# A change to a kernel

A Trainium2 kernel in raw Bass. Each change is traced through the code before it is run; then its result is given, and at the end why.

## The inputs

From the reference program:

~~~python
kernel_name = 'mk_gnn_resnorm_d4_gnn_r16_5ad15f'
~~~

The reference program's inputs, by name, type and shape:

~~~text
x: float32 [3125, 128]
src: int32 [103125]
dst: int32 [103125]
edge_weight: float32 [103125]
L0_gnn_Wq: float32 [128, 128]
L0_gnn_bq: float32 [128]
L0_gnn_Wk: float32 [128, 128]
L0_gnn_bk: float32 [128]
L0_gnn_Wv: float32 [128, 128]
L0_gnn_bv: float32 [128]
L0_gnn_Wo: float32 [128, 128]
L0_gnn_bo: float32 [128]
L0_gnn_ln1_g: float32 [128]
L0_gnn_ln1_b: float32 [128]
L0_gnn_W1: float32 [128, 512]
L0_gnn_b1: float32 [512]
L0_gnn_W2: float32 [512, 128]
L0_gnn_b2: float32 [128]
L0_gnn_ln2_g: float32 [128]
L0_gnn_ln2_b: float32 [128]
L1_gnn_W_self: float32 [2, 128, 128]
L1_gnn_b_self: float32 [2, 128]
L1_gnn_W_neigh: float32 [2, 128, 128]
L1_gnn_b_neigh: float32 [2, 128]
L1_gnn_layer_bias: float32 [2, 128]
L1_gnn_W_agg: float32 [128, 128]
L1_gnn_b_agg: float32 [128]
L2_gnn_W1l: float32 [128, 128]
L2_gnn_b1l: float32 [128]
L2_gnn_W1r: float32 [128, 128]
L2_gnn_b1r: float32 [128]
L2_gnn_a1: float32 [4, 32]
L2_gnn_c1: float32 [128]
L2_gnn_g1: float32 [128]
L2_gnn_be1: float32 [128]
L2_gnn_W2l: float32 [128, 128]
L2_gnn_b2l: float32 [128]
L2_gnn_W2r: float32 [128, 128]
L2_gnn_b2r: float32 [128]
L2_gnn_a2: float32 [4, 32]
L2_gnn_c2: float32 [128]
L2_gnn_g2: float32 [128]
L2_gnn_be2: float32 [128]
L2_gnn_W3l: float32 [128, 128]
L2_gnn_b3l: float32 [128]
L2_gnn_W3r: float32 [128, 128]
L2_gnn_b3r: float32 [128]
L2_gnn_a3: float32 [1, 128]
L2_gnn_c3: float32 [128]
L2_gnn_g3: float32 [128]
L2_gnn_be3: float32 [128]
L3_gnn_W: float32 [128, 128]
L3_gnn_b: float32 [128]
L3_gnn_gamma: float32 [128]
L3_gnn_beta: float32 [128]
~~~

## The kernel

This version passes the check below. Parts that the changes do not touch are left out, as marked.

~~~python
from contextlib import ExitStack
import concourse.bass as bass
import concourse.mybir as mybir
F32 = mybir.dt.float32
I32 = mybir.dt.int32
ALU = mybir.AluOpType
ACT = mybir.ActivationFunctionType
X_AXIS = mybir.AxisListType.X
P = 128
N_NODES = 3125
N_EDGES = 103125
D = 128
BLOCKS = -(-N_NODES // P)
GROUP = 4
WIDE = GROUP * D
GROUPS = -(-BLOCKS // GROUP)
BLOCKS_PAD = GROUPS * GROUP
NODES_PAD = BLOCKS_PAD * P
FULL_BLOCKS = N_NODES // P
LAST_NODES = N_NODES - FULL_BLOCKS * P
CHUNKS = -(-N_EDGES // P)
BODY = 16
TURNS = -(-(CHUNKS + BLOCKS - 1) // BODY)
STEPS = TURNS * BODY
STEP_GROUPS = STEPS // GROUP
BODY_GROUPS = BODY // GROUP
HALF = BODY // 2
STEP_COLS = -(-STEPS // P)
STEPS_PAD = STEP_COLS * P
EDGES_PER_ROW = CHUNKS + 2
TABLE_CHUNKS = EDGES_PER_ROW
# ... lines 32 to 37 stand in the diff
PART_COLS = PARTS * EXTRA
PART_WIDE = 128
EXTRA_SPLIT = 10
# ... lines 41 to 47 left out
class Count:
    def __init__(self, sem):
        self.sem, self.base = sem, 0
    def at(self, n):
        return n + self.base
    def advance(self, n):
        self.base += n
class Builder:
    def __init__(self, nc, ctx, ins, out):
        self.nc, self.ctx, self.ins, self.out = nc, ctx, ins, out
        self.counts = {}
        self.names = 0
    def sb(self, ctx, name, shape, dt=F32):
        self.names += 1
        return ctx.enter_context(self.nc.sbuf_tensor(f"{name}_{self.names}", shape, dt))
    def dram(self, name, shape, dt=F32):
        return self.nc.dram_tensor(f"scratch_{name}", shape, dt).ap()
    def fresh(self):
        self.names += 1
        return self.names
    def count(self, name):
        if name not in self.counts:
            self.counts[name] = Count(self.ctx.enter_context(self.nc.semaphore(f"s_{name}")))
        return self.counts[name]
    def bank(self, b):
        return self.ps[:, b * 512:(b + 1) * 512]
class Chain:
    def __init__(self, eng, count):
        self.eng, self.count, self.n = eng, count, 0
    def __call__(self, ins):
        self.n += 1
        ins.then_inc(self.count.sem, 1)
        self.eng.wait_ge(self.count.sem, self.count.at(self.n))
def rows_of(vec, n):
    return bass.AP(tensor=vec.tensor, offset=vec.offset, ap=[[0, P], [1, n]])
def node_rows(table, lo, width):
    return table.rearrange("(b p) w -> p b w", p=P)[:, :, lo:lo + width]
def over_groups(t):
    return t.rearrange("p (k d) -> p k d", d=D)
def node_sweeps(B, steps):
    place, made = {}, {"tensor": 0, "vector": 0, "scalar": 0, "sync": 0}
    for name, eng, after, emit in steps:
# ... lines 90 to 114 left out
def grp(t, g, width=WIDE):
    return t[:, bass.ds(g * width, width)]
def store_step(name, table, lo, src, after):
    return (name, "sync", after, lambda eng, g: eng.dma_start(
        node_rows(table, lo, D)[:, g * GROUP:(g + 1) * GROUP, :], over_groups(grp(src, g))))
# ... lines 120 to 142 left out
def add_step(name, dst, a, b, after, op=ALU.add):
    return (name, "vector", after, lambda eng, g: eng.tensor_tensor(grp(dst, g), grp(a, g), grp(b, g), op))
def scale_heads_step(name, dst, src, factor, heads, after):
    n = GROUP * heads
    def f(eng, g):
        s = grp(factor, g, n).rearrange("p (m o) -> p m o", o=1).to_broadcast([P, n, D // heads])
        return eng.tensor_tensor(grp(dst, g).rearrange("p (m d) -> p m d", m=n),
                                 grp(src, g).rearrange("p (m d) -> p m d", m=n), s, ALU.mult)
    return (name, "vector", after, f)
# ... lines 152 to 154 left out
def layernorm_steps(B, name, dst, src, after, gamma=None, beta=None):
# ... lines 156 to 166 left out
        return eng.activation(grp(rs, g, GROUP), var, ACT.Sqrt, bias=B.eps[:, 0:1])
# ... lines 168 to 177 left out
    def centre(eng, g):
        for k in range(GROUP):
            c, mean, _ = block_of(g, k)
            ins = eng.scalar_tensor_tensor(out=dst[:, c], in0=src[:, c], scalar=mean, in1=gamma[:, :],
                                           op0=ALU.subtract, op1=ALU.mult)
        return ins
    def scale(eng, g):
        for k in range(GROUP):
            c, _, rstd = block_of(g, k)
            ins = eng.scalar_tensor_tensor(out=dst[:, c], in0=dst[:, c], scalar=rstd, in1=beta[:, :],
                                           op0=ALU.mult, op1=ALU.add)
        return ins
    steps = [(name + ".stats", "vector", after, stats),
             (name + ".aggr", "vector", [name + ".stats"], aggregate),
             (name + ".root", "scalar", [name + ".aggr"], root)]
# ... lines 193 to 200 left out
    landed = B.count("load")
    with B.nc.Block() as block:
        @block.sync
        def _(eng):
            for dst, src in pairs:
                eng.dma_start(dst, src, allow_slow_non_contiguous=True).then_inc(landed.sem, 16)
            eng.wait_ge(landed.sem, landed.at(16 * len(pairs)))
# ... lines 208 to 214 left out
        def _(eng):
            for j, (_, src) in enumerate(pairs):
                eng.transpose(B.ps[:, j * 512:j * 512 + D], src, B.ident[:, :]).then_inc(pe.sem, 1)
        @block.scalar
        def _(eng):
            for j, (dst, _) in enumerate(pairs):
                eng.wait_ge(pe.sem, pe.at(j + 1))
                eng.activation(dst, B.ps[:, j * 512:j * 512 + D], ACT.Copy).then_inc(act.sem, 1)
# ... lines 223 to 232 left out
    ve, pe, dma = B.count("edge_ve"), B.count("edge_pe"), B.count("edge_dma")
# ... lines 234 to 240 left out
        before, after = B.sb(ctx, "before", [P, P]), B.sb(ctx, "after", [P, P])
        row_i = B.sb(ctx, "row_i", [P, P], I32)
        row, same, part = (B.sb(ctx, n, [P, P]) for n in ("row", "same", "part"))
        col = {k: B.sb(ctx, "col_" + k, [P, 1], ap.dtype) for k, ap in tab.items()}
        edge_p, key, count, rank, total, later, place = (
            B.sb(ctx, n, [P, 1]) for n in ("edge_p", "key", "count", "rank", "total", "later", "place"))
# ... lines 247 to 252 left out
            def _(eng):
                eng.wait_ge(ve.sem, ve.at(1))
                flat = tab["dst"].tensor
                eng.dma_start(follow[0:P - 1, :], bass.AP(tensor=flat, offset=1, ap=[[EDGES_PER_ROW, P - 1], [1, EDGES_PER_ROW]])
                              ).then_inc(dma.sem, 16)
                eng.dma_start(follow[P - 1:P, 0:EDGES_PER_ROW - 1],
                              bass.AP(tensor=flat, offset=1 + (P - 1) * EDGES_PER_ROW,
                                      ap=[[EDGES_PER_ROW, 1], [1, EDGES_PER_ROW - 1]])).then_inc(dma.sem, 16)
# ... lines 261 to 274 left out
            def _(eng):
                eng.wait_ge(ve.sem, ve.at(3))
                eng.matmul(B.ps[:, 0:1], ones[:, :], n_falls[:, :], start=True, stop=True).then_inc(pe.sem, 1)
# ... lines 278 to 282 left out
        def ts(dst, a, s1, s2, op1, op2=None):
# ... lines 284 to 366 left out
def lay_out_edges(B):
    nc = B.nc
    ins = B.ins
    tab = {k: B.dram("tab_" + k, [TABLE_CHUNKS, P], dt)
           for k, dt in (("src", I32), ("dst", I32), ("w", F32))}
    block_of_step = B.dram("block_of_step", [STEPS_PAD], F32)
    L = STEPS * P
    B.keys = B.dram("keys", [L + 2, 1])
    keys = B.keys.tensor
    flat = {"src": ins["src"], "dst": ins["dst"], "w": ins["edge_weight"]}
    with ExitStack() as ctx:
        full = {k: B.sb(ctx, "full_" + k, [P, EDGES_PER_ROW], F32 if k == "w" else I32) for k in tab}
        dst_f = B.sb(ctx, "dst_f", [P, EDGES_PER_ROW])
        junk = B.sb(ctx, "junk", [P, EDGES_PER_ROW])
# ... lines 381 to 384 left out
        iota_i = B.sb(ctx, "iota_i", [P, P], I32)
        step_i = B.sb(ctx, "step_i", [P, STEP_COLS], I32)
        block_i = B.sb(ctx, "block_i", [P, BLOCKS - 1], I32)
        step_f = B.sb(ctx, "step_f", [P, STEP_COLS])
# ... lines 389 to 392 left out
        chunk_i = B.sb(ctx, "chunk_i", [P, STEP_COLS], I32)
        rows = {k: B.sb(ctx, "rows_" + k, [P, STEP_COLS, P], F32 if k == "w" else I32) for k in tab}
# ... lines 395 to 401 left out
        ones = B.sb(ctx, "ones", [P, P])
        ve, po, pe, dma = (B.count(n) for n in ("edge_ve", "edge_po", "edge_pe", "edge_dma"))
# ... lines 404 to 406 left out
        kept = [B.count(f"kept{q}") for q in range(BODY_GROUPS)]
# ... lines 408 to 421 left out
            def _(eng):
                eng.iota(iota_i[:, :], [[1, P]], base=0, channel_multiplier=0)
                eng.iota(step_i[:, :], [[P, STEP_COLS]], base=0, channel_multiplier=1)
                eng.iota(block_i[:, :], [[1, BLOCKS - 1]], base=1, channel_multiplier=0)
                eng.wait_ge(ve.sem, ve.at(1))
                eng.affine_select(out=B.ident[:, :], in_=B.ident[:, :], compare_op=ALU.not_equal, fill=1.0,
                                  base=0, pattern=[[-1, P]], channel_multiplier=1)
        ve.advance(1)
        with nc.Block() as block:
# ... lines 431 to 464 left out
                link(eng.tensor_copy(dst_f[:, :], full["dst"][:, :]))
# ... lines 466 to 490 left out
            def _(eng):
                eng.wait_ge(ve.sem, ve.at(3 + BLOCKS - 1))
                eng.matmul(B.ps[:, 0:BLOCKS - 1], ones[:, :], below[:, :], start=True, stop=True).then_inc(pe.sem, 1)
# ... lines 494 to 500 left out
        with nc.Block() as block:
            @block.gpsimd
            def _(eng):
# ... lines 504 to 509 left out
                        n += 1
                eng.dma_start(block_of_step.rearrange("(c p) -> p c", p=P), block_f[:, :],
                              allow_slow_non_contiguous=True).then_inc(gat.sem, 16)
# ... lines 513 to 518 stand in the diff
                eng.dma_start(reg_f[:, :], block_of_step.rearrange("(o s) -> o s", o=1)).then_inc(dma.sem, 16)
                eng.wait_ge(ve.sem, ve.at(4))
                for c in range(STEP_COLS):
                    m = min(P, STEPS - c * P)
                    eng.dma_start(bass.AP(tensor=keys, offset=1 + c * P * P, ap=[[P, m], [1, P]]),
                                  key[0:m, c, :]).then_inc(dma.sem, 16)
                eng.wait_ge(dma.sem, dma.at(16 * (1 + STEP_COLS)))
                for c in range(STEP_COLS):
                    m = min(P, STEPS - c * P)
                    eng.dma_start(key_next[0:m, c, :],
                                  bass.AP(tensor=keys, offset=2 + c * P * P, ap=[[P, m], [1, P]])).then_inc(dma.sem, 16)
            @block.vector
            def _(eng):
                link = Chain(eng, ve)
                eng.tensor_copy(src_f[:, :, :], rows["src"][:, :, :])
                eng.memset(key_next[:, :, :], 0.0)
                base = base_f[:, :].rearrange("p (c o) -> p c o", o=1).to_broadcast([P, STEP_COLS, P])
                link(eng.tensor_tensor(local[:, :, :], rows["dst"][:, :, :], base, ALU.subtract))
# ... lines 537 to 539 left out
                eng.wait_ge(dma.sem, dma.at(16 * (1 + 2 * STEP_COLS)))
                link(eng.tensor_tensor(key_next[:, :, :], key[:, :, :], key_next[:, :, :], ALU.not_equal))
                columns = B.columns[:, :].rearrange("p (i c s) -> p i c s", c=2, s=BODY)
# ... lines 543 to 565 left out
            def _(eng):
                for j, t in enumerate((B.edge_src, B.edge_local, B.edge_weight, B.edge_last)):
                    eng.wait_ge(pe.sem, pe.at(j + 1))
                    at = (j % 2) * 1024
                    eng.activation(t[:, :], B.ps[:, at:at + STEPS_PAD], ACT.Copy).then_inc(act.sem, 1)
# ... lines 571 to 578 left out
class ColumnRegisters:
    def __init__(self, B, eng, with_extras=False):
        self.B, self.eng, self.tables = B, eng, 2 if with_extras else 1
        self.regs = [eng.alloc_register(f"column{B.fresh()}") for j in range(self.tables * BODY)]
    def load(self, turn):
        self.eng.load(self.regs, self.B.columns[0:1, bass.ds(turn * (2 * BODY), self.tables * BODY)])
        top = (BLOCKS - 1) * D, COLUMNS - PART_WIDE
        values = [self.eng.snap(r, donate=True, min_val=0, max_val=top[j // BODY]) for j, r in enumerate(self.regs)]
        return values[:BODY], values[BODY:]
    def free(self):
        for r in self.regs:
            self.eng.free_register(r)
def gather_rows(B, eng, slots, table, width, s, sems):
    eng.indirect_dma_start(slots[:, s * width:(s + 1) * width], None, table,
                           bass.IndirectOffsetOnAxis(ap=B.index_ring[:, s:s + 1], axis=0)
                           ).then_inc(sems[s].sem, 16)
# ... lines 595 to 657 stand in the diff
    with ExitStack() as ctx:
        rows = B.sb(ctx, "rows", [P, BODY * width])
        hot = B.sb(ctx, "hot", [P, 2, GROUP, P])
        hot_t = B.sb(ctx, "hot_t", [P, 2, GROUP * P])
        z = B.sb(ctx, "z", [P, 2, WIDE])
        landed = [B.count(f"gather{s}") for s in range(BODY)]
        kept = [B.count(f"kept{q}") for q in range(BODY_GROUPS)]
        index, hot_made, turned, hot_kept, asked, zed = (
            B.count(n) for n in ("index", "hot", "turned", "hot_kept", "asked", "zed"))
        wait_holder = B.count("wait_holder")
# ... lines 668 to 671 left out
        with nc.Block() as block:
            @block.gpsimd
            def _(eng):
                with eng.Fori(0, TURNS) as i:
                    for h in range(2):
                        eng.wait_ge(index.sem, index.at(h + 1) + i * 2)
                        for q in range(2 * h, 2 * h + 2):
                            eng.wait_ge(kept[q].sem, kept[q].at(0) + i * 16)
                            eng.sem_inc(wait_holder.sem, 1)
# ... lines 681 to 770 left out
def segment_softmax(B, heads, scale, logits, extra, with_max):
    nc = B.nc
    slices = min(P // heads, 64)
    R = heads * slices
# ... lines 775 to 793 left out
        stage = B.sb(ctx, "stage", [P, 2, batch * R])
        pe, act, ve, dma, staged = (B.count(n) for n in ("seg_pe", "seg_act", "seg_ve", "seg_dma", "seg_staged"))
# ... lines 796 to 801 left out
            def _(eng):
                for h in range(heads):
                    eng.dma_start(key[h * slices:(h + 1) * slices, :],
                                  bass.AP(tensor=keys, offset=0, ap=[[L, slices], [1, L + 2]])).then_inc(dma.sem, 16)
# ... lines 806 to 920 left out
        hot = B.sb(ctx, "vhot", [P, BODY_GROUPS, GROUP, P])
# ... lines 922 to 925 left out
        loaded = [B.count(f"loaded{q}") for q in range(BODY_GROUPS)]
        mixed, used, hot_made, halved, split = (B.count(n) for n in ("mixed", "used", "vhot", "halved", "split"))
# ... lines 928 to 935 left out
            def _(eng):
                with eng.Fori(0, TURNS) as i:
                    for q in range(BODY_GROUPS):
                        n = i * BODY_GROUPS + q
                        eng.wait_ge(mixed.sem, mixed.at(1) + n)
                        eng.dma_start(vals[:, q, :], B.spool[bass.ds(n * P, P), :]).then_inc(loaded[q].sem, 16)
# ... lines 942 to 1011 left out
    for at, lo, hi in ((EXTRA_AT, 0, EXTRA_SPLIT), (EXTRA_REST_AT, EXTRA_SPLIT, BLOCKS)):
# ... lines 1013 to 1035 left out
def attention_layer(B):
# ... lines 1037 to 1039 left out
    table = B.dram("kv", [NODES_PAD, 2 * D])
    with ExitStack() as ctx:
# ... lines 1042 to 1053 left out
                        steps = transpose_steps(B, "xt", B.x, xt, [])
# ... lines 1055 to 1074 left out
        agg, tr = (B.sb(ctx, n, [P, GROUPS * WIDE]) for n in ("agg", "tr"))
# ... lines 1076 to 1088 left out
        steps = [scale_heads_step("agg", agg, B.ps, inv, heads, [])]
        steps += transpose_steps(B, "aggt", agg, tr, ["agg"])
# ... lines 1091 to 1095 left out
        before = "ht"
# ... lines 1097 to 1100 left out
        steps += [matmul_step("ff", B, [(h1[c], w2[:, c, :]) for c in range(hidden)], [before]),
                  add_row_step("ff_b", tr, B.ps, vec["b2"], ALU.add, ["ff"]),
                  add_step("res2", agg, agg, tr, ["ff_b"])]
# ... lines 1104 to 1117 stand in the diff
        b_out = B.sb(ctx, "b_out", [P, D])
        load(B, [(raw["self0"][:, :], ins["L1_gnn_W_self"][0]), (raw["self1"][:, :], ins["L1_gnn_W_self"][1]),
                 (raw["neigh0"][:, :], ins["L1_gnn_W_neigh"][0]), (raw["neigh1"][:, :], ins["L1_gnn_W_neigh"][1]),
                 (raw["out"][:, :], ins["L1_gnn_W_agg"]), (b_out[:, :], rows_of(ins["L1_gnn_b_agg"], D))]
             + [(bias[l][j][:, :], rows_of(ins["L1_gnn_" + n][l], D))
                for l in range(layers) for j, n in enumerate(("b_self", "b_neigh", "layer_bias"))])
        turn_weights(B, [(wt[k][:, :], raw[k][:, :]) for k in raw])
        vector_work(B, [("vector", lambda e, l=l, j=j: e.tensor_tensor(bias[l][0][:, :], bias[l][0][:, :],
# ... lines 1126 to 1143 stand in the diff
                          add_step("res", B.x, B.x, agg, ["o"])]
                steps += layernorm_steps(B, "x", B.x, B.x, ["res"])
            node_sweeps(B, steps)
            cur = h
def gatv2_layers(B):
    table = B.dram("gat", [NODES_PAD, D])
    with ExitStack() as ctx:
# ... lines 1151 to 1154 left out
        for layer, wt in weights.items():
# ... lines 1156 to 1159 left out
        for layer, heads in ((1, 4), (2, 4), (3, 1)):
            wt = weights[layer]
            cur = B.x if layer == 1 else h
            with ExitStack() as lctx:
                own = B.sb(lctx, "own", [P, BLOCKS_PAD * heads])
                with ExitStack() as tctx:
                    tr, z = (B.sb(tctx, n, [P, GROUPS * WIDE]) for n in ("gat_tr", "gat_z"))
                    steps = transpose_steps(B, "xt", cur, tr, [])
# ... lines 1168 to 1186 left out
                top, tot, new, we, ws = (B.sb(lctx, n, [P, BLOCKS_PAD * heads]) for n in ("top", "tot", "new", "we", "ws"))
# ... lines 1188 to 1212 left out
                steps += [("h", "scalar", ["ln"], lambda eng, g: eng.activation(grp(h, g), grp(h, g), ACT.Relu))]
                if layer == 3:
                    steps += [add_step("res", B.x, B.x, h, ["h"])]
# ... lines 1216 to 1234 stand in the diff
        steps += [add_step("res", a, a, B.x, ["ln"])]
        steps += layernorm_steps(B, "x", B.x, a, ["res"])
        node_sweeps(B, steps)
    store(B, [(B.out[0:FULL_BLOCKS * P, :].rearrange("(b p) d -> p b d", p=P), over_groups(B.x[:, 0:FULL_BLOCKS * D])),
              (B.out[FULL_BLOCKS * P:N_NODES, :], B.x[0:LAST_NODES, FULL_BLOCKS * D:(FULL_BLOCKS + 1) * D])])
def build(nc, ins, out):
    with ExitStack() as ctx:
        B = Builder(nc, ctx, ins, out)
        B.ps = ctx.enter_context(nc.psum_tensor("sums", [P, 8 * 512], F32))
        B.x = B.sb(ctx, "x", [P, GROUPS * WIDE])
        B.ident = B.sb(ctx, "ident", [P, P])
        B.zeros = B.sb(ctx, "zeros", [P, 512], mybir.dt.bfloat16)
        B.iota = B.sb(ctx, "iota", [P, P])
        B.eps = B.sb(ctx, "eps", [P, 1])
        B.edge_src, B.edge_local, B.edge_weight, B.edge_last = (
            B.sb(ctx, n, [P, STEPS_PAD]) for n in ("edge_src", "edge_local", "edge_weight", "edge_last"))
        B.index_ring = B.sb(ctx, "index_ring", [P, BODY], I32)
        B.columns = B.sb(ctx, "columns", [1, STEPS * 2], mybir.dt.uint16)
        B.ln_stats = B.sb(ctx, "ln_stats", [P, BLOCKS_PAD * 6])
        B.ln_mean_var = B.sb(ctx, "ln_mean_var", [P, BLOCKS_PAD * 2])
        B.ln_rstd = B.sb(ctx, "ln_rstd", [P, BLOCKS_PAD])
        B.degree, B.degree_1, B.inv_degree, B.root_degree = (
# ... lines 1257 to 1264 stand in the diff
        normalised_gcn_layer(B)
def kernel(**inputs):
    import numpy as np
# ... lines 1268 to 1279 left out
~~~

## The check

Each version is built for the chip and then run in the instruction-level simulator with its race detector on. The run must end, and the outputs must be finite and agree with the reference within bounds. A version can fail by a data race, a semaphore race, a deadlock, NaN or inf, wrong values, a read of memory that it has not written, or a refusal by the build. The simulator fills memory that was never written with NaN and refuses most reads of bytes that still belong to an earlier tile.

## Change 1, to the kernel above

~~~diff
--- before.py
+++ after.py
@@ -32,6 +32,20 @@
 FULL_ROWS = N_EDGES // EDGES_PER_ROW
 LAST_EDGES = N_EDGES - FULL_ROWS * EDGES_PER_ROW
 NO_NODE = 2 * 4096
+WIN = 8
+WINDOWS = BLOCKS * P // WIN
+BLOCK_WINDOWS = P // WIN
+SPAN = BLOCKS * WIN
+A_GROUP = 6
+A_TURN = 2 * A_GROUP
+A_TURNS = 104
+A_STEPS = A_TURNS * A_TURN
+A_COLS = -(-(A_STEPS + A_GROUP) // P)
+A_PAD = A_COLS * P
+TARGETS = -(-WINDOWS // P)
+A_SLOTS = 8
+A_WIDE = BLOCKS * P
+assert CHUNKS + WINDOWS - 1 <= A_STEPS and A_TURN <= BLOCK_WINDOWS
 EXTRA = 9
 COLUMNS = 8 * 512
 PARTS = 3
@@ -513,6 +527,7 @@
                 n += 1
                 eng.wait_ge(gat.sem, gat.at(16 * n))
         gat.advance(16 * (3 * STEP_COLS + 1))
+        B.tab = tab
         with nc.Block() as block:
             @block.sync
             def _(eng):
@@ -595,63 +610,363 @@
 def clear_sums(B, eng):
     for b in range(8):
         eng.matmul(B.bank(b), B.zeros[:, 0:P], B.zeros[:, :], start=True, stop=True, skip_group_check=True)
-def gcn_pass(B, table):
+class AdjacencySteps:
+    def __init__(self, B, ctx):
+        self.lo, self.at, self.w = (B.sb(ctx, n, [P, A_PAD]) for n in ("adj_lo", "adj_at", "adj_w"))
+        self.iota = B.sb(ctx, "adj_iota", [P, SPAN])
+        u16 = mybir.dt.uint16
+        self.pe_table = B.sb(ctx, "adj_pe_table", [1, 2 * A_STEPS], u16)
+        self.evac_table = B.sb(ctx, "adj_evac_table", [1, 2 * A_STEPS], u16)
+        self.need_table = B.sb(ctx, "adj_need_table", [1, A_TURNS], u16)
+        self.end_table = B.sb(ctx, "adj_end_table", [1, BLOCKS], u16)
+def lay_out_adjacency(B, A):
+    nc = B.nc
+    ve, po, pe, dma, act = (B.count(n) for n in ("adj_ve", "adj_po", "adj_pe", "adj_dma", "adj_act"))
+    found = [B.count(f"adj_found{c}") for c in range(TARGETS)]
+    picked = [B.count(f"adj_picked{k}") for k in range(3)]
+    table_rows = {k: bass.AP(tensor=B.tab[k].tensor, offset=0, ap=[[EDGES_PER_ROW, P], [1, EDGES_PER_ROW]])
+                  for k in ("dst",)}
+    with ExitStack() as ctx:
+        first_i = B.sb(ctx, "first_i", [P, 1], I32)
+        first = B.sb(ctx, "first", [P, 1])
+        ones = B.sb(ctx, "a_ones", [P, P])
+        diag = B.sb(ctx, "diag", [P, A_COLS, P])
+        target_i = B.sb(ctx, "target_i", [P, TARGETS], I32)
+        window_i = B.sb(ctx, "window_i", [P, TARGETS], I32)
+        step_i = B.sb(ctx, "a_step_i", [P, A_COLS], I32)
+        iota_i = B.sb(ctx, "a_iota_i", [P, SPAN], I32)
+        target, window_no, row_f, start_f = (B.sb(ctx, n, [P, TARGETS]) for n in ("target", "window_no", "row_f", "start_f"))
+        row_i, start_i = (B.sb(ctx, n, [P, TARGETS], I32) for n in ("a_row_i", "a_start_i"))
+        hay = B.sb(ctx, "hay", [P, TARGETS, EDGES_PER_ROW], I32)
+        junk = B.sb(ctx, "a_junk", [P, EDGES_PER_ROW])
+        bounds = B.sb(ctx, "bounds", [P, TARGETS * P])
+        step_f, window, chunk = (B.sb(ctx, n, [P, A_COLS]) for n in ("a_step_f", "a_window", "a_chunk"))
+        chunk_i = B.sb(ctx, "a_chunk_i", [P, A_COLS], I32)
+        rows = {k: B.sb(ctx, "a_rows_" + k, [P, A_COLS, P], F32 if k == "w" else I32) for k in B.tab}
+        hi_i, lo_i = (B.sb(ctx, n, [P, A_COLS, P], I32) for n in ("hi_i", "lo_i"))
+        at, lo, dst = (B.sb(ctx, n, [P, A_COLS, P]) for n in ("a_at", "a_lo", "a_dst"))
+        w_row, last, fin, tmp = (B.sb(ctx, n, [1, A_PAD]) for n in ("w_row", "w_last", "w_fin", "w_tmp"))
+        spare_i = B.sb(ctx, "spare_i", [1, A_STEPS], I32)
+        spare = B.sb(ctx, "spare", [1, A_STEPS])
+        w_int, fin_int, part_int = (B.sb(ctx, n, [1, A_PAD], I32) for n in ("w_int", "fin_int", "part_int"))
+        with nc.Block() as block:
+            @block.sync
+            def _(eng):
+                eng.dma_start(first_i[:, :], table_rows["dst"][:, 0:1], allow_slow_non_contiguous=True).then_inc(dma.sem, 16)
+                eng.wait_ge(dma.sem, dma.at(16))
+            @block.gpsimd
+            def _(eng):
+                eng.iota(target_i[:, :], [[WIN * P, TARGETS]], base=0, channel_multiplier=WIN)
+                eng.iota(window_i[:, :], [[P, TARGETS]], base=0, channel_multiplier=1)
+                eng.iota(step_i[:, :], [[P, A_COLS]], base=0, channel_multiplier=1)
+                eng.iota(spare_i[:, :], [[0, A_TURNS], [WIN, A_TURN]], base=2 * A_WIDE, channel_multiplier=0)
+                eng.iota(iota_i[:, :], [[1, SPAN]], base=0, channel_multiplier=0).then_inc(po.sem, 1)
+                for c in range(TARGETS):
+                    eng.wait_ge(ve.sem, ve.at(2 + TARGETS + 2))
+                    eng.indirect_dma_start(hay[:, c, :], None, table_rows["dst"],
+                                           bass.IndirectOffsetOnAxis(ap=row_i[:, c:c + 1], axis=0)).then_inc(found[c].sem, 16)
+                for c in range(TARGETS):
+                    eng.wait_ge(found[c].sem, found[c].at(16))
+            @block.vector
+            def _(eng):
+                link = Chain(eng, ve)
+                eng.memset(ones[:, :], 1.0)
+                eng.wait_ge(po.sem, po.at(1))
+                eng.tensor_copy(target[:, :], target_i[:, :])
+                eng.tensor_copy(window_no[:, :], window_i[:, :])
+                eng.tensor_copy(step_f[:, :], step_i[:, :])
+                eng.tensor_copy(spare[:, :], spare_i[:, :])
+                eng.tensor_copy(A.iota[:, :], iota_i[:, :])
+                eng.wait_ge(dma.sem, dma.at(16))
+                link(eng.tensor_copy(first[:, :], first_i[:, :]))
+                link(eng.tensor_scalar(diag[:, 0, :], B.ident[:, :], first[:, 0:1], None, ALU.mult))
+                eng.wait_ge(pe.sem, pe.at(1))
+                for c in range(TARGETS):
+                    link(eng.tensor_scalar(junk[:, 0:P], B.ps[:, 0:P], target[:, c:c + 1], 0.0, ALU.is_lt, ALU.add,
+                                           accum_out=row_f[:, c:c + 1]))
+                link(eng.tensor_scalar(row_f[:, :], row_f[:, :], -1.0, 0.0, ALU.add, ALU.max))
+                link(eng.tensor_copy(row_i[:, :], row_f[:, :]))
+                link(eng.tensor_scalar(row_f[:, :], row_f[:, :], float(EDGES_PER_ROW), None, ALU.mult))
+                for c in range(TARGETS):
+                    eng.wait_ge(found[c].sem, found[c].at(16))
+                    link(eng.tensor_scalar(junk[:, :], hay[:, c, :], target[:, c:c + 1], 0.0, ALU.is_lt, ALU.add,
+                                           accum_out=start_f[:, c:c + 1]))
+                link(eng.tensor_tensor(start_f[:, :], start_f[:, :], row_f[:, :], ALU.add))
+                link(eng.tensor_copy(start_i[:, :], start_f[:, :]))
+                link(eng.tensor_scalar(start_i[:, :], start_i[:, :], 7, None, ALU.arith_shift_right))
+                link(eng.tensor_copy(start_f[:, :], start_i[:, :]))
+                link(eng.tensor_tensor(start_f[:, :], start_f[:, :], window_no[:, :], ALU.add))
+                for c in range(TARGETS):
+                    ins = eng.tensor_scalar(diag[:, c, :], B.ident[:, :], start_f[:, c:c + 1], None, ALU.mult)
+                link(ins)
+                eng.wait_ge(pe.sem, pe.at(2))
+                link(eng.tensor_copy(bounds[:, :], B.ps[:, 512:512 + TARGETS * P]))
+                for c in range(A_COLS):
+                    link(eng.tensor_scalar(junk[:, 0:WINDOWS - 1], bounds[:, 1:WINDOWS], step_f[:, c:c + 1], 0.0,
+                                           ALU.is_le, ALU.add, accum_out=window[:, c:c + 1]))
+                link(eng.tensor_tensor(chunk[:, :], step_f[:, :], window[:, :], ALU.subtract))
+                link(eng.tensor_scalar(chunk[:, :], chunk[:, :], float(TABLE_CHUNKS - 1), None, ALU.min))
+                link(eng.tensor_copy(chunk_i[:, :], chunk[:, :]))
+            @block.tensor
+            def _(eng):
+                eng.wait_ge(ve.sem, ve.at(2))
+                eng.matmul(B.ps[:, 0:P], ones[:, :], diag[:, 0, :], start=True, stop=True).then_inc(pe.sem, 1)
+                eng.wait_ge(ve.sem, ve.at(2 + TARGETS + 3 + TARGETS + 6))
+                eng.matmul(B.ps[:, 512:512 + TARGETS * P], ones[:, :], diag[:, 0:TARGETS, :], start=True, stop=True
+                           ).then_inc(pe.sem, 1)
+        ve.advance(2 + TARGETS + 3 + TARGETS + 6 + 1 + A_COLS + 3)
+        po.advance(1)
+        pe.advance(2)
+        dma.advance(16)
+        for c in found:
+            c.advance(16)
+        turned_at = 29
+        with nc.Block() as block:
+            @block.gpsimd
+            def _(eng):
+                for j, k in enumerate(("src", "dst", "w")):
+                    for c in range(A_COLS):
+                        eng.indirect_dma_start(rows[k][:, c, :], None, B.tab[k][:, :],
+                                               bass.IndirectOffsetOnAxis(ap=chunk_i[:, c:c + 1], axis=0)
+                                               ).then_inc(picked[j].sem, 16)
+                for j in range(3):
+                    eng.wait_ge(picked[j].sem, picked[j].at(16 * A_COLS))
+            @block.vector
+            def _(eng):
+                link = Chain(eng, ve)
+                for c in range(A_COLS):
+                    ins = eng.tensor_scalar(diag[:, c, :], B.ident[:, :], window[:, c:c + 1], None, ALU.mult)
+                link(ins)
+                link(eng.tensor_scalar(window[:, :], window[:, :], float(WIN), None, ALU.mult))
+                eng.wait_ge(pe.sem, pe.at(1))
+                link(eng.tensor_copy(w_row[:, :], B.ps[0:1, 0:A_PAD]))
+                eng.tensor_copy(w_int[:, :], w_row[:, :])
+                link(eng.memset(last[:, :], 1.0))
+                link(eng.tensor_tensor(last[:, 0:A_STEPS - 1], w_row[:, 1:A_STEPS], w_row[:, 0:A_STEPS - 1], ALU.not_equal))
+                link(eng.tensor_tensor(fin[:, :], w_row[:, :], last[:, :], ALU.add))
+                link(eng.tensor_scalar(fin[:, :], fin[:, :], -1.0, None, ALU.add))
+                link(eng.tensor_copy(fin_int[:, :], fin[:, :]))
+                pe_table = A.pe_table[:, :].rearrange("p (i c s) -> p i c s", c=2, s=A_TURN)
+                evac_table = A.evac_table[:, :].rearrange("p (i c s) -> p i c s", c=2, s=A_TURN)
+                def by_turn(t):
+                    return t[:, 0:A_STEPS].rearrange("p (i s) -> p i s", s=A_TURN)
+                link(eng.tensor_scalar(part_int[:, :], w_int[:, :], A_SLOTS - 1, None, ALU.bitwise_and))
+                link(eng.tensor_scalar(pe_table[:, :, 0, :], by_turn(part_int), 512.0, None, ALU.mult))
+                link(eng.tensor_scalar(part_int[:, :], w_int[:, :], 1, None, ALU.add))
+                link(eng.tensor_scalar(part_int[:, :], part_int[:, :], A_SLOTS - 1, None, ALU.bitwise_and))
+                link(eng.tensor_scalar(pe_table[:, :, 1, :], by_turn(part_int), 512.0, None, ALU.mult))
+                link(eng.tensor_scalar(part_int[:, :], fin_int[:, :], A_SLOTS - 1, None, ALU.bitwise_and))
+                link(eng.tensor_scalar(evac_table[:, :, 0, :], by_turn(part_int), 512.0, None, ALU.mult))
+                link(eng.tensor_scalar(part_int[:, :], fin_int[:, :], BLOCK_WINDOWS - 1, None, ALU.bitwise_and))
+                link(eng.tensor_scalar(tmp[:, :], part_int[:, :], float(WIN), None, ALU.mult))
+                link(eng.tensor_scalar(part_int[:, :], fin_int[:, :], BLOCK_WINDOWS, None, ALU.bitwise_and))
+                link(eng.tensor_scalar(fin[:, :], part_int[:, :], float(A_WIDE // BLOCK_WINDOWS), None, ALU.mult))
+                link(eng.tensor_tensor(tmp[:, :], tmp[:, :], fin[:, :], ALU.add))
+                link(eng.tensor_tensor(tmp[:, 0:A_STEPS], tmp[:, 0:A_STEPS], spare[:, :], ALU.subtract))
+                link(eng.tensor_tensor(tmp[:, :], tmp[:, :], last[:, :], ALU.mult))
+                link(eng.tensor_tensor(evac_table[:, :, 1, :], by_turn(tmp), by_turn(spare), ALU.add))
+                link(eng.tensor_scalar(part_int[:, :], w_int[:, :], 4, None, ALU.arith_shift_right))
+                link(eng.tensor_scalar(A.need_table[:, :], by_turn(part_int)[:, :, A_TURN - 1], 1.0, None, ALU.add))
+                link(eng.memset(A.end_table[:, :], A_STEPS))
+                link(eng.tensor_copy(A.end_table[:, 0:BLOCKS - 1],
+                                     bounds[0:1, 0:BLOCKS * BLOCK_WINDOWS].rearrange("p (k j) -> p k j", j=BLOCK_WINDOWS)[:, 1:BLOCKS, 0]))
+                eng.wait_ge(picked[0].sem, picked[0].at(16 * A_COLS))
+                eng.tensor_scalar(lo_i[:, :, :], rows["src"][:, :, :], P - 1, None, ALU.bitwise_and)
+                link(eng.tensor_scalar(hi_i[:, :, :], rows["src"][:, :, :], 7, None, ALU.arith_shift_right))
+                link(eng.tensor_copy(lo[:, :, :], lo_i[:, :, :]))
+                eng.tensor_scalar(at[:, :, :], hi_i[:, :, :], float(WIN), None, ALU.mult)
+                eng.wait_ge(picked[1].sem, picked[1].at(16 * A_COLS))
+                link(eng.tensor_tensor(dst[:, :, :], rows["dst"][:, :, :], window[:, :].rearrange(
+                    "p (c o) -> p c o", o=1).to_broadcast([P, A_COLS, P]), ALU.subtract))
+                link(eng.tensor_scalar(dst[:, :, :], dst[:, :, :], -0.5, WIN - 0.5, ALU.max, ALU.min))
+                link(eng.tensor_tensor(at[:, :, :], at[:, :, :], dst[:, :, :], ALU.add))
+            @block.tensor
+            def _(eng):
+                eng.wait_ge(ve.sem, ve.at(1))
+                for c in range(0, A_COLS, 4):
+                    n = min(4, A_COLS - c)
+                    ins = eng.matmul(B.ps[:, c * P:(c + n) * P], ones[:, :], diag[:, c:c + n, :], start=True, stop=True)
+                ins.then_inc(pe.sem, 1)
+                eng.wait_ge(ve.sem, ve.at(turned_at))
+                for c in range(A_COLS):
+                    ins = eng.transpose(B.ps[:, 2048 + c * P:2048 + (c + 1) * P], lo[:, c, :], B.ident[:, :])
+                ins.then_inc(pe.sem, 1)
+                eng.wait_ge(ve.sem, ve.at(turned_at + 3))
+                for c in range(A_COLS):
+                    ins = eng.transpose(B.ps[:, c * P:(c + 1) * P], at[:, c, :], B.ident[:, :])
+                ins.then_inc(pe.sem, 1)
+                eng.wait_ge(picked[2].sem, picked[2].at(16 * A_COLS))
+                eng.wait_ge(act.sem, act.at(1))
+                for c in range(A_COLS):
+                    ins = eng.transpose(B.ps[:, 2048 + c * P:2048 + (c + 1) * P], rows["w"][:, c, :], B.ident[:, :])
+                ins.then_inc(pe.sem, 1)
+            @block.scalar
+            def _(eng):
+                for j, (t, base) in enumerate(((A.lo, 2048), (A.at, 0), (A.w, 2048))):
+                    eng.wait_ge(pe.sem, pe.at(j + 2))
+                    eng.activation(t[:, :], B.ps[:, base:base + A_PAD], ACT.Copy).then_inc(act.sem, 1)
+        ve.advance(turned_at + 3)
+        pe.advance(4)
+        act.advance(3)
+        for c in picked:
+            c.advance(16 * A_COLS)
+def build_adjacency(B):
     nc = B.nc
     with ExitStack() as ctx:
-        rows = B.sb(ctx, "gcn_rows", [P, BODY * D])
-        hot = B.sb(ctx, "gcn_hot", [P, BODY, P])
-        landed = [B.count(f"gather{s}") for s in range(BODY)]
-        index, hot_made, used = (B.count(n) for n in ("index", "hot", "used"))
-        wait_holder = B.count("wait_holder")
+        A = AdjacencySteps(B, ctx)
+        lay_out_adjacency(B, A)
+        lo = B.sb(ctx, "lo_hot", [P, 2, A_GROUP, P])
+        at = B.sb(ctx, "at_hot", [P, 2, A_GROUP, SPAN])
+        stage = B.sb(ctx, "stage", [P, 3 * A_WIDE + P])
+        hots, weighed, summed, copied, room, kept = (
+            B.count("adj_" + n) for n in ("hots", "weighed", "summed", "copied", "room", "kept"))
+        def steps_of(t, n):
+            return t[:, bass.ds(n * A_GROUP, A_GROUP)].rearrange("p (k o) -> p k o", o=1)
+        def load_table(eng, regs, table, i, top):
+            eng.load(regs, table[0:1, bass.ds(i * (2 * A_TURN), 2 * A_TURN)])
+            values = [eng.snap(r, donate=True, min_val=0, max_val=top[j // A_TURN]) for j, r in enumerate(regs)]
+            return values[:A_TURN], values[A_TURN:]
         with nc.Block() as block:
+            @block.vector
+            def _(eng):
+                def make(n, slot):
+                    eng.wait_ge(summed.sem, summed.at(A_GROUP) + n * A_GROUP)
+                    eng.tensor_tensor(at[:, slot, :, :],
+                                      A.iota[:, :].rearrange("p (o n) -> p o n", o=1).to_broadcast([P, A_GROUP, SPAN]),
+                                      steps_of(A.at, n).to_broadcast([P, A_GROUP, SPAN]), ALU.is_equal)
+                    eng.tensor_tensor(lo[:, slot, :, :],
+                                      B.iota[:, :].rearrange("p (o n) -> p o n", o=1).to_broadcast([P, A_GROUP, P]),
+                                      steps_of(A.lo, n).to_broadcast([P, A_GROUP, P]), ALU.is_equal).then_inc(hots.sem, 1)
+                make(0, 0)
+                with eng.Fori(0, A_TURNS) as i:
+                    for g in range(2):
+                        make(i * 2 + (g + 1), (g + 1) % 2)
             @block.scalar
             def _(eng):
-                with eng.Fori(0, TURNS) as i:
-                    for h in range(2):
-                        eng.wait_ge(used.sem, used.at(h + 1) + i * 2)
-                        eng.activation(B.index_ring[:, h * HALF:(h + 1) * HALF],
-                                       B.edge_src[:, bass.ds(i * BODY + h * HALF, HALF)], ACT.Copy
-                                       ).then_inc(index.sem, 1)
-            @block.gpsimd
-            def _(eng):
-                with eng.Fori(0, TURNS) as i:
-                    for h in range(2):
-                        eng.wait_ge(index.sem, index.at(h + 1) + i * 2)
-                        eng.sem_inc(wait_holder.sem, 1)
-                        for s in range(h * HALF, (h + 1) * HALF):
-                            gather_rows(B, eng, rows, table, D, s, landed)
+                def weigh(n, slot):
+                    eng.wait_ge(hots.sem, hots.at(1) + n)
+                    for k in range(A_GROUP):
+                        ins = eng.activation(lo[:, slot, k, :], lo[:, slot, k, :], ACT.Copy,
+                                             scale=A.w[:, bass.ds(n * A_GROUP + k, 1)])
+                    ins.then_inc(weighed.sem, 1)
+                regs = [eng.alloc_register(f"evac{B.fresh()}") for j in range(2 * A_TURN)]
+                need = eng.alloc_register(f"need{B.fresh()}")
+                weigh(0, 0)
+                with eng.Fori(0, A_TURNS) as i:
+                    read, write = load_table(eng, regs, A.evac_table, i, ((A_SLOTS - 1) * 512, 2 * A_WIDE + (A_TURN - 1) * WIN))
+                    eng.load(need, A.need_table[0:1, bass.ds(i, 1)])
+                    eng.wait_ge(room.sem, eng.snap(need, min_val=1, max_val=BLOCKS) + room.at(0))
+                    for g in range(2):
+                        weigh(i * 2 + (g + 1), (g + 1) % 2)
+                        for k in range(A_GROUP):
+                            j = g * A_GROUP + k
+                            eng.wait_ge(summed.sem, summed.at(2 * A_GROUP + j + 1) + i * A_TURN)
+                            eng.activation(stage[:, bass.ds(write[j], A_WIDE)].rearrange("p (h d) -> p h d", d=P)[:, :, 0:WIN],
+                                           B.ps[:, bass.ds(read[j], SPAN)].rearrange("p (h d) -> p h d", d=WIN),
+                                           ACT.Copy).then_inc(copied.sem, 1)
+                for r in regs + [need]:
+                    eng.free_register(r)
+            @block.tensor
+            def _(eng):
+                eng.sem_inc(summed.sem, 2 * A_GROUP)
+                eng.sem_inc(copied.sem, A_SLOTS)
+                clear_sums(B, eng)
+                regs = [eng.alloc_register(f"slot{B.fresh()}") for j in range(2 * A_TURN)]
+                with eng.Fori(0, A_TURNS) as i:
+                    here, after = load_table(eng, regs, A.pe_table, i, ((A_SLOTS - 1) * 512,) * 2)
+                    for g in range(2):
+                        eng.wait_ge(hots.sem, hots.at(g + 1) + i * 2)
+                        eng.wait_ge(weighed.sem, weighed.at(g + 1) + i * 2)
+                        for k in range(A_GROUP):
+                            j = g * A_GROUP + k
+                            eng.wait_ge(copied.sem, copied.at(3 + j) + i * A_TURN)
+                            eng.matmul(B.ps[:, bass.ds(after[j], SPAN)], B.zeros[:, 0:P], B.zeros[:, 0:SPAN],
+                                       start=True, stop=True, skip_group_check=True)
+                            ins = eng.matmul(B.ps[:, bass.ds(here[j], SPAN)], lo[:, g, k, :], at[:, g, k, :],
+                                             start=False, stop=True, skip_group_check=True)
+                            ins.then_inc(summed.sem, 1)
+                for r in regs:
+                    eng.free_register(r)
+            @block.sync
+            def _(eng):
+                eng.sem_inc(room.sem, 2)
+                end = eng.alloc_register(f"end{B.fresh()}")
+                with eng.Fori(0, BLOCKS) as b:
+                    eng.load(end, A.end_table[0:1, bass.ds(b, 1)])
+                    eng.wait_ge(copied.sem, eng.snap(end, min_val=1, max_val=A_STEPS) + copied.at(A_SLOTS))
+                    eng.dma_start(B.adj[bass.ds(b * P, P), :], stage[:, bass.ds((b % 2) * A_WIDE, A_WIDE)]).then_inc(kept.sem, 16)
+                    eng.wait_ge(kept.sem, kept.at(16) + b * 16)
+                    eng.sem_inc(room.sem, 1)
+                eng.free_register(end)
+        hots.advance(2 * A_TURNS + 1)
+        weighed.advance(2 * A_TURNS + 1)
+        summed.advance(A_STEPS + 2 * A_GROUP)
+        copied.advance(A_STEPS + A_SLOTS)
+        room.advance(BLOCKS + 2)
+        kept.advance(16 * BLOCKS)
+def node_rows_of(B, dst, scratch, per_node):
+    nc = B.nc
+    ve, pe, act = B.count("rows_ve"), B.count("rows_pe"), B.count("rows_act")
+    with ExitStack() as ctx:
+        ones = B.sb(ctx, "row_ones", [P, P])
+        with nc.Block() as block:
             @block.vector
             def _(eng):
-                with eng.Fori(0, TURNS) as i:
-                    for h in range(2):
-                        eng.wait_ge(used.sem, used.at(h + 1) + i * 2)
-                        for s in range(h * HALF, (h + 1) * HALF):
-                            t = i * BODY + s
-                            ins = eng.tensor_scalar(hot[:, s, :], B.iota[:, :], B.edge_local[:, bass.ds(t, 1)],
-                                                    B.edge_weight[:, bass.ds(t, 1)], ALU.is_equal, ALU.mult)
-                        ins.then_inc(hot_made.sem, 1)
+                eng.memset(ones[:, :], 1.0)
+                for g in range(GROUPS):
+                    eng.tensor_tensor(over_groups(grp(scratch, g)),
+                                      B.ident[:, :].rearrange("p (o n) -> p o n", o=1).to_broadcast([P, GROUP, P]),
+                                      per_node[:, g * GROUP:(g + 1) * GROUP].rearrange("p (k o) -> p k o", o=1).to_broadcast([P, GROUP, P]),
+                                      ALU.mult).then_inc(ve.sem, 1)
             @block.tensor
             def _(eng):
-                eng.sem_inc(used.sem, 2)
-                clear_sums(B, eng)
-                columns = ColumnRegisters(B, eng)
-                with eng.Fori(0, TURNS) as i:
-                    sum_at, _ = columns.load(i)
-                    for h in range(2):
-                        eng.wait_ge(hot_made.sem, hot_made.at(h + 1) + i * 2)
-                        for k in range(HALF):
-                            s = h * HALF + k
-                            eng.wait_ge(landed[s].sem, landed[s].at(16) + i * 16)
-                            ins = eng.matmul(B.ps[:, bass.ds(sum_at[s], D)], hot[:, s, :],
-                                             rows[:, s * D:(s + 1) * D], start=False, stop=True,
-                                             skip_group_check=True)
-                        ins.then_inc(used.sem, 1)
-                columns.free()
-        for c in landed:
-            c.advance(16 * TURNS)
-        index.advance(2 * TURNS)
-        hot_made.advance(2 * TURNS)
-        used.advance(2 * TURNS + 2)
+                for g in range(GROUPS):
+                    eng.wait_ge(ve.sem, ve.at(g + 1))
+                    eng.matmul(B.bank(g), ones[:, :], grp(scratch, g), start=True, stop=True).then_inc(pe.sem, 1)
+            @block.scalar
+            def _(eng):
+                for g in range(GROUPS):
+                    eng.wait_ge(pe.sem, pe.at(g + 1))
+                    eng.activation(grp(dst, g), B.bank(g), ACT.Copy).then_inc(act.sem, 1)
+        ve.advance(GROUPS)
+        pe.advance(GROUPS)
+        act.advance(GROUPS)
+HI_PIECE = 5
+PIECES = BLOCKS // HI_PIECE
+RING = 4
+def adjacency_pass(B, x):
+    nc = B.nc
+    with ExitStack() as ctx:
+        piece = B.sb(ctx, "piece", [P, RING, GROUP, HI_PIECE, P])
+        loaded = [B.count(f"piece{r}") for r in range(RING)]
+        used = B.count("piece_used")
+        order = [(g, c) for g in range(GROUPS) for c in range(PIECES)]
+        adj = B.adj.rearrange("(b p) (h d) -> p b h d", p=P, d=P)
+        def width(g):
+            return min(GROUP, BLOCKS - g * GROUP)
+        with nc.Block() as block:
+            @block.sync
+            def _(eng):
+                for n, (g, c) in enumerate(order):
+                    if n >= RING:
+                        eng.wait_ge(used.sem, used.at(n - RING + 1))
+                    eng.dma_start(piece[:, n % RING, 0:width(g), :, :],
+                                  adj[:, g * GROUP:g * GROUP + width(g), c * HI_PIECE:(c + 1) * HI_PIECE, :]
+                                  ).then_inc(loaded[n % RING].sem, 16)
+            @block.tensor
+            def _(eng):
+                eng.matmul(B.bank(GROUPS - 1), B.zeros[:, 0:P], B.zeros[:, :], start=True, stop=True, skip_group_check=True)
+                for n, (g, c) in enumerate(order):
+                    eng.wait_ge(loaded[n % RING].sem, loaded[n % RING].at(16 * (n // RING + 1)))
+                    for h in range(HI_PIECE):
+                        b = c * HI_PIECE + h
+                        ins = eng.matmul(B.ps[:, g * WIDE:g * WIDE + width(g) * P], x[:, b * D:(b + 1) * D],
+                                         piece[:, n % RING, 0:width(g), h, :],
+                                         start=(b == 0 and g < GROUPS - 1), stop=(b == BLOCKS - 1), skip_group_check=True)
+                    ins.then_inc(used.sem, 1)
+        for r in range(RING):
+            loaded[r].advance(16 * len(range(r, len(order), RING)))
+        used.advance(len(order))
 def score_pass(B, table, width, heads, queries, att, logits):
     nc = B.nc
     dim = D // heads
@@ -1104,14 +1419,12 @@
         steps += layernorm_steps(B, "ln2", agg, agg, ["res2"], vec["ln2_g"], vec["ln2_b"])
         steps += [add_step("res3", B.x, B.x, agg, ["ln2"])]
         steps += layernorm_steps(B, "x", B.x, B.x, ["res3"])
-        steps += [store_step("store", B.gcn_table, 0, B.x, ["x"])]
         node_sweeps(B, steps)
 def gcn_layers(B):
     ins = B.ins
     layers = 2
-    table = B.gcn_table
     with ExitStack() as ctx:
-        h, agg, tr, trx = (B.sb(ctx, n, [P, GROUPS * WIDE]) for n in ("h", "gagg", "gtr", "gtrx"))
+        h, agg, tr, trx, inv_row = (B.sb(ctx, n, [P, GROUPS * WIDE]) for n in ("h", "gagg", "gtr", "gtrx", "inv_row"))
         raw = {k: B.sb(ctx, k, [P, D]) for k in ("self0", "self1", "neigh0", "neigh1", "out")}
         wt = {k: B.sb(ctx, k + "_t", [P, D]) for k in raw}
         bias = {l: [B.sb(ctx, f"bias{l}{j}", [P, D]) for j in range(3)] for l in range(layers)}
@@ -1126,18 +1439,16 @@
                                                                        bias[l][j][:, :], ALU.add))
                         for l in range(layers) for j in (1, 2)])
         cur = B.x
+        node_rows_of(B, inv_row, tr, B.inv_degree)
         for l in range(layers):
-            gcn_pass(B, table)
-            steps = [add_step("sum", agg, B.ps, cur, []),
-                     scale_heads_step("mean", agg, agg, B.inv_degree, 1, ["sum"])]
-            steps += transpose_steps(B, "aggt", agg, tr, ["mean"])
-            steps += transpose_steps(B, "xt", cur, trx, ["aggt"])
-            steps += [matmul_step("mm", B, [(trx, wt[f"self{l}"][:, :]), (tr, wt[f"neigh{l}"][:, :])], ["aggt", "xt"]),
+            node_sweeps(B, transpose_steps(B, "xt", cur, trx, []))
+            adjacency_pass(B, cur)
+            steps = [add_step("sum", agg, B.ps, trx, []),
+                     add_step("mean", tr, agg, inv_row, ["sum"], ALU.mult)]
+            steps += [matmul_step("mm", B, [(trx, wt[f"self{l}"][:, :]), (tr, wt[f"neigh{l}"][:, :])], ["mean"]),
                       add_row_step("pre", agg, B.ps, bias[l][0], ALU.add, ["mm"]),
                       leaky_step("h", h, agg, ["pre"])]
-            if l < layers - 1:
-                steps += [store_step("store", table, 0, h, ["h"])]
-            else:
+            if l == layers - 1:
                 steps += transpose_steps(B, "ht", h, tr, ["h"])
                 steps += [matmul_step("mm2", B, [(tr, wt["out"][:, :])], ["ht"]),
                           add_row_step("o", agg, B.ps, b_out, ALU.add, ["mm2"]),
@@ -1216,19 +1527,18 @@
                     steps += layernorm_steps(B, "x", B.x, B.x, ["res"])
                 node_sweeps(B, steps)
 def normalised_gcn_layer(B):
-    table = B.dram("norm", [NODES_PAD, D])
     ins = B.ins
     with ExitStack() as ctx:
-        a, tr = (B.sb(ctx, n, [P, GROUPS * WIDE]) for n in ("na", "ntr"))
+        a, tr, root_row = (B.sb(ctx, n, [P, GROUPS * WIDE]) for n in ("na", "ntr", "root_row"))
         wt = {n: B.sb(ctx, "n_" + n, [P, D]) for n in ("W", "b", "gamma", "beta")}
         load(B, [(wt["W"][:, :], ins["L3_gnn_W"])]
              + [(wt[n][:, :], rows_of(ins["L3_gnn_" + n], D)) for n in ("b", "gamma", "beta")])
-        node_sweeps(B, [scale_heads_step("s", a, B.x, B.root_degree, 1, []), store_step("store", table, 0, a, ["s"])])
-        gcn_pass(B, table)
-        steps = [scale_heads_step("s", a, B.ps, B.root_degree, 1, []),
-                 add_step("sum", a, a, B.x, ["s"])]
-        steps += transpose_steps(B, "t", a, tr, ["sum"])
-        steps += [matmul_step("mm", B, [(tr, wt["W"][:, :])], ["t"]),
+        node_rows_of(B, root_row, tr, B.root_degree)
+        node_sweeps(B, [scale_heads_step("s", a, B.x, B.root_degree, 1, [])] + transpose_steps(B, "t", B.x, tr, []))
+        adjacency_pass(B, a)
+        steps = [add_step("s", a, B.ps, root_row, [], ALU.mult),
+                 add_step("sum", tr, a, tr, ["s"]),
+                 matmul_step("mm", B, [(tr, wt["W"][:, :])], ["sum"]),
                   add_row_step("b", a, B.ps, wt["b"], ALU.add, ["mm"]),
                   ("gelu", "scalar", ["b"], lambda eng, g: eng.activation(grp(a, g), grp(a, g), ACT.Gelu))]
         steps += layernorm_steps(B, "ln", a, a, ["gelu"], wt["gamma"], wt["beta"])
@@ -1257,8 +1567,9 @@
             B.sb(ctx, n, [P, BLOCKS_PAD]) for n in ("degree", "degree_1", "inv_degree", "root_degree"))
         B.extra_sums = B.sb(ctx, "extra_sums", [P, BLOCKS_PAD, EXTRA])
         B.spool = B.dram("spool", [STEP_GROUPS * P, WIDE])
-        B.gcn_table = B.dram("gcn", [NODES_PAD, D])
+        B.adj = B.dram("adj", [BLOCKS * P, A_WIDE])
         lay_out_edges(B)
+        build_adjacency(B)
         attention_layer(B)
         gcn_layers(B)
         gatv2_layers(B)
~~~

### Trace

1. Hunks in order.
   - Constants: windows of 8 nodes, 12-step turns, 8 PSUM slots.
   - `B.tab = tab` keeps the sorted DRAM tables.
   - `gcn_pass` goes. `AdjacencySteps`, `lay_out_adjacency`, `build_adjacency` (new `adj_*` semaphores, all banks, `stage`), `node_rows_of` and `adjacency_pass` (`piece`, banks 0-6) arrive.
   - The attention layer loses its table store.
   - `gcn_layers` and `normalised_gcn_layer` work on transposed sums with `inv_row` or `root_row`.
   - `build` adds `B.adj` and the call.

2. Constants. BLOCKS 25, GROUPS 7, CHUNKS 806, EDGES_PER_ROW 808. WINDOWS 400, SPAN 200, A_STEPS 1248, A_COLS 10, A_PAD 1280, TARGETS 4, A_WIDE 3200. The assert asks 806+399=1205 ≤ 1248 and 12 ≤ 16; both hold.

3. Space in the largest new scope. Persistent tensors take about 37 KiB and `AdjacencySteps` about 26 KiB. The layout scratch (`hay` 12.6, `rows` 15, integer and float cubes 25, single-row tensors 44 and the rest) is near 109 KiB. The total is about 172 KiB of about 208. `gcn_layers` with `piece` (40 KiB) is near 155 KiB.

4. First layout block, vector count. Links: `first` 1, `diag` 2, four counts to 6, clamp 7, `row_i` 8, scaled `row_f` 9, four `hay` counts 13, five start operations 18, `diag` 19, `bounds` 20, ten windows 30, three chunk operations 33. Pool waits for `2 + TARGETS + 2` = 8, when `row_i` exists. The second matmul waits for 19. The advance is 19+1+10+3 = 33.

5. Is the search right? `row_f` counts rows whose first dst is below the target, less one. The count inside that row plus 808·row is the first edge with dst ≥ target. `bounds[W] = (start>>7)+W`, so bounds rise by at least 1 and every window has a step. Steps of W cover chunks start(W)>>7 to start(W+1)>>7. Does the table need full dst order? `edge_last` comes from `key` against `key_next` per edge, and the segment work relies on it; the ordering code itself is left out.
   Tail: step 1247 gives chunk 848, clamped to 807, which lies wholly past edge 103125. With dst 8192 the clamp yields 7.5, so `at` is fractional and matches no `iota`. Edges below the window give -0.5, likewise no match. Are the pad rows so filled? The fill is left out, though `NO_NODE` is made for it.

6. Second layout block. Links: `diag` 1, window 2, `w_row` 3, memset 4, `last` 5, `fin` 6 and 7, `fin_int` 8, PE table 9-13, evac table 14-23, need 24-25, end 26-27, `hi_i` 28, `lo` 29. This equals `turned_at = 29`, and `at` is finished at 32. Does the transpose of `at` into columns 0-1279 overtake the `w_row` read? It waits for 32 and that read is link 3. The third transpose reuses columns 2048-3327 only after `act.at(1)`. ScalarE waits for pe 2, 3, 4, matching the four increments. The w gather is awaited through `picked[2]` at 160, the full count of ten DMAs on one semaphore, so no partial-count hazard arises.

7. Evacuation table. For a last step, `fin` = w and the address is 8·(w&15) + (w&16)·200, giving 0 or 3200 plus the window offset. For other steps `last`=0 and the address is the spare, 6400+8j. The maximum is 6488+3200 = 9688 ≤ 9728. At step 0 without last, `fin_int` = -1, and -1&7 = 7: is bank 7 written? `clear_sums` writes all eight banks before the first matmul, whose completion ScalarE awaits.

8. PSUM ring. PE step n waits `copied` ≥ 3+n with 8 given at the start, so copies 0..n-6 are done and n-5..n-1 may run. Windows grow by at most one per step, so an outstanding copy reads a window at least w-6 for a non-last step, at least w-5 for a last one, and below w in either case. PE clears w+1 and adds into w. The distance from w+1 down to w-6 is 7, never 8, so no bank is shared: for w=100 the clear goes to bank 5 and the reads touch at most banks 6, 7, 0, 1, 2, 3; the add goes to bank 4. Reads of the current window wait for its last step.
   `has_written`: the Trainium skill's PSUM page says a first matmul clears a whole bank's bits and a later one adds where a bit is set. Each clear writes 200 columns and sets them before window w+1 starts; repeated clears hit only the coming window. Window 0 uses the initial clear.

9. Hot ring. `make(n)` waits 6+6n with 12 given: groups through n-2 are summed. The last call, n=208, reads columns 1248-1253 of 1280 and waits 1254, reachable since the total is 1260. `weigh(n)` waits n+1; PE group n waits n+1 of both. Hots and weighed end at 209, matching the advances.
   Cycle? `weigh(n+1)` needs group n-1 summed. Its last step 6n-1 needs copies 0..6n-7, and ScalarE has already issued those through 6n-1. No cycle.

10. Stage and store. `need` is block+1 of the turn's last step; `room` starts at 2, so block b requires b-1 stores, through b-2. A 12-step turn cannot contain steps of b-2 and b, because a block has at least 16 steps. Sync waits `copied` ≥ 8+end, where end is `bounds[16(b+1)]` and 1248 for block 24. Could those 8 be met by ScalarE alone? Its first copy waits on `summed` from a matmul behind the tensor queue's `sem_inc`, so both parties are ordered. Each store is awaited before `room` rises. All 16 windows of a block fill 25×8 columns each, hence every byte of the half is written.

11. `adjacency_pass`. There are 35 pieces; slot n%4 reloads after `used` ≥ n-3, when piece n-4 is consumed. Loads per slot are 9, 9, 9, 8, the advances given. Layout: `adj` row is dst block and src low, columns src block and dst low. Thus x block times piece yields [D, dst], transposed as the consumers expect. Banks 0-5 start at b=0. Bank 6 is 128 wide, so it is cleared whole first, then accumulated with start false over set bits; the full 512-column read in `add_step` is defined.
   The load has four written dims, with h and d contiguous. The Trainium skill does not give a dimension limit, so that remains a small build risk. So do the 3-D moving operand against a 2-D output and the per-partition `scale` on Copy; the latter agrees with the ScalarE page, which allows pointer scale.

12. Row factors. `node_rows_of` multiplies ident by per-node values and sums over partitions, so an inf pad would poison a block. Padded `inv_degree` was already multiplied into `agg` before PE transposes; its formula is left out. Degree plus one would be finite. Counts 1..7 match on all three engines. Padded x rows now enter a contraction with zero weights and must also be finite; their fill is left out, and layernorm adds eps before its root.

13. Layer algebra. (A·x + x)·inv in transposed form matches the old sum and mean. `trx` is made before h is overwritten. `mm` rewrites bank g only after `mean` or `sum`, hence after the PSUM read. In the last layer ps·root + xᵀ matches the old formula. No visible reader of `B.gcn_table` remains.

14. Weighing. No fault is established. The riskiest access is the clear of slot w+1 beside outstanding evacuations; `eng.wait_ge(copied.sem, copied.at(3 + j) + i * A_TURN)` closes it with one slot spare. Residual risk lies in operand forms at build and in unseen pad values. The forecast is a pass.

Verdict before the run: it passes the check (chance of passing: 80 in 100).

### Result

The version passed the check. It also gave the right result on a Trainium2 chip.

## Why change 1 passed

A near version failed with a data race:

~~~text
RaceCondition: Single-core race (core 0)
WRITE(stage_124) without proper synchronization with prior op WRITE(stage_124) which is Activation instruction #20, but this WRITE is only synchronized with Activation instructions through #13.
Prior Instruction I-1338 : ACT Activation out=[dt.float32@stage_124_set:R[Activation_tmp_1336][[9600, 128], [128, 25], [1, 8]]] in=[dt.float32@sums_set:R[Activation_tmp_1332][[4096, 128], [1, 200]], 0, 1, 0] func=ActivationFunctionType.Copy  update:S[s_adj_copied]++1
[cut]
~~~

From that version to this one (the hunks that bear on the fault; 5 others are left out):

~~~diff
--- before.py
+++ after.py
@@ -647,4 +647,6 @@
         at, lo, dst = (B.sb(ctx, n, [P, A_COLS, P]) for n in ("a_at", "a_lo", "a_dst"))
         w_row, last, fin, tmp = (B.sb(ctx, n, [1, A_PAD]) for n in ("w_row", "w_last", "w_fin", "w_tmp"))
+        spare_i = B.sb(ctx, "spare_i", [1, A_STEPS], I32)
+        spare = B.sb(ctx, "spare", [1, A_STEPS])
         w_int, fin_int, part_int = (B.sb(ctx, n, [1, A_PAD], I32) for n in ("w_int", "fin_int", "part_int"))
         with nc.Block() as block:
@@ -658,4 +660,5 @@
                 eng.iota(window_i[:, :], [[P, TARGETS]], base=0, channel_multiplier=1)
                 eng.iota(step_i[:, :], [[P, A_COLS]], base=0, channel_multiplier=1)
+                eng.iota(spare_i[:, :], [[0, A_TURNS], [WIN, A_TURN]], base=2 * A_WIDE, channel_multiplier=0)
                 eng.iota(iota_i[:, :], [[1, SPAN]], base=0, channel_multiplier=0).then_inc(po.sem, 1)
                 for c in range(TARGETS):
@@ -673,4 +676,5 @@
                 eng.tensor_copy(window_no[:, :], window_i[:, :])
                 eng.tensor_copy(step_f[:, :], step_i[:, :])
+                eng.tensor_copy(spare[:, :], spare_i[:, :])
                 eng.tensor_copy(A.iota[:, :], iota_i[:, :])
                 eng.wait_ge(dma.sem, dma.at(16))
@@ -717,5 +721,5 @@
         for c in found:
             c.advance(16)
-        turned_at = 28
+        turned_at = 29
         with nc.Block() as block:
             @block.gpsimd
@@ -757,8 +761,9 @@
                 link(eng.tensor_scalar(tmp[:, :], part_int[:, :], float(WIN), None, ALU.mult))
                 link(eng.tensor_scalar(part_int[:, :], fin_int[:, :], BLOCK_WINDOWS, None, ALU.bitwise_and))
-                link(eng.tensor_scalar(fin[:, :], part_int[:, :], float(A_WIDE // BLOCK_WINDOWS), -2.0 * A_WIDE, ALU.mult, ALU.add))
+                link(eng.tensor_scalar(fin[:, :], part_int[:, :], float(A_WIDE // BLOCK_WINDOWS), None, ALU.mult))
                 link(eng.tensor_tensor(tmp[:, :], tmp[:, :], fin[:, :], ALU.add))
+                link(eng.tensor_tensor(tmp[:, 0:A_STEPS], tmp[:, 0:A_STEPS], spare[:, :], ALU.subtract))
                 link(eng.tensor_tensor(tmp[:, :], tmp[:, :], last[:, :], ALU.mult))
-                link(eng.tensor_scalar(evac_table[:, :, 1, :], by_turn(tmp), 2.0 * A_WIDE, None, ALU.add))
+                link(eng.tensor_tensor(evac_table[:, :, 1, :], by_turn(tmp), by_turn(spare), ALU.add))
                 link(eng.tensor_scalar(part_int[:, :], w_int[:, :], 4, None, ALU.arith_shift_right))
                 link(eng.tensor_scalar(A.need_table[:, :], by_turn(part_int)[:, :, A_TURN - 1], 1.0, None, ALU.add))
@@ -813,7 +818,7 @@
         lo = B.sb(ctx, "lo_hot", [P, 2, A_GROUP, P])
         at = B.sb(ctx, "at_hot", [P, 2, A_GROUP, SPAN])
-        stage = B.sb(ctx, "stage", [P, 3 * A_WIDE])
-        hots, weighed, summed, used, copied, room, kept = (
-            B.count("adj_" + n) for n in ("hots", "weighed", "summed", "used", "copied", "room", "kept"))
+        stage = B.sb(ctx, "stage", [P, 3 * A_WIDE + P])
+        hots, weighed, summed, copied, room, kept = (
+            B.count("adj_" + n) for n in ("hots", "weighed", "summed", "copied", "room", "kept"))
         def steps_of(t, n):
             return t[:, bass.ds(n * A_GROUP, A_GROUP)].rearrange("p (k o) -> p k o", o=1)
@@ -849,5 +854,5 @@
                 weigh(0, 0)
                 with eng.Fori(0, A_TURNS) as i:
-                    read, write = load_table(eng, regs, A.evac_table, i, ((A_SLOTS - 1) * 512, 2 * A_WIDE))
+                    read, write = load_table(eng, regs, A.evac_table, i, ((A_SLOTS - 1) * 512, 2 * A_WIDE + (A_TURN - 1) * WIN))
                     eng.load(need, A.need_table[0:1, bass.ds(i, 1)])
                     eng.wait_ge(room.sem, eng.snap(need, min_val=1, max_val=BLOCKS) + room.at(0))
~~~

Each of the 1248 steps makes one ScalarE evacuation into `stage`. A step that does not end a window writes to a dummy place past the two block halves.

The nearest ordering is indirect. PE step n waits `copied.at(3 + j) + i * A_TURN`, which with 8 given covers copies 0..n-6. ScalarE's copy n waits for that step's `summed`. So copy n is ordered behind copy n-6 and earlier, not behind n-5..n-1.

The near version gave every such step the same address, 6400 (`2.0 * A_WIDE`). The message shows a `[128, 25], [1, 8]` write into `stage`, Activation #20, followed by another unsynchronized `stage` write, ordered only through #13. The second writer is cut; it is likely another dummy evacuation close behind.

Now `spare` gives 6400+8j with j the step in the turn, so a dummy address returns after 12 steps, more than the 6 needed. `3 * A_WIDE + P` holds 6488+3200 = 9688 of 9728 columns. Real addresses differ per window, and a half is reused only through `room`. The deciding rule, that overlapping writes need synchronization even when both are ScalarE's, comes from the message. The dummy columns are never stored, since sync reads columns 0..6399.

The trace in hindsight. The forecast was right, but the step that matters is missing. Step 7 found the spares "6400+8j" and checked only bounds; no step asked whether two evacuations may write the same `stage` columns. Step 8 had the needed fact, copies 0..n-6 done, and used it for PSUM only.

Step 8's bound of w-6 for a non-last step is safe but looser than it need be: a non-last step n-5 shares its window with n-4, so its window is at least w-4 and its read at least w-5. The windows from w-5 to w+1 take at most seven of the 8 slots, which leaves the one slot spare that step 14 names.

Steps 5 and 12 rested on left-out fills, and step 11 on unseen operand limits; the pass settles these for this build and these inputs.

To carry over. When unwanted results of ScalarE go to a dummy address, check write against write there even on one engine: with no drain between, the address must not return sooner than the semaphore chain orders, here 6 steps against a reuse distance of 12.
